# A change to a kernel

A Trainium2 kernel in raw Bass. Each change is traced through the code before it is run; then its result is given, and at the end why.

## The inputs

The reference program's inputs, by name, type and shape:

~~~text
L0_attn_a_x: float32 [32, 256, 128]
L0_attn_a_Wq: float32 [128, 128]
L0_attn_a_Wk: float32 [128, 128]
L0_attn_a_Wq2: float32 [128, 128]
L0_attn_a_Wk2: float32 [128, 128]
L0_attn_a_Wv: float32 [128, 128]
L0_attn_a_Wproj: float32 [128, 128]
L0_attn_b_W_charge: float32 [1, 128]
L0_attn_b_b_charge: float32 [1]
L0_attn_b_W_shell: float32 [64, 128]
L0_attn_b_b_shell: float32 [64]
L0_attn_b_omega: float32 [32, 64]
L0_attn_b_rff_bias: float32 [32]
L0_attn_b_W_combine: float32 [64, 320]
L0_attn_b_W_v: float32 [128, 128]
L0_attn_b_b_v: float32 [128]
L0_attn_b_W_out: float32 [128, 128]
L0_attn_b_b_out: float32 [128]
L0_attn_b_log_temp: float32 []
L0_ffn_centroids: float32 [8, 128]
L0_ffn_ln_g: float32 [128]
L0_ffn_ln_b: float32 [128]
L0_ffn_w1: float32 [8, 128, 512]
L0_ffn_b1: float32 [8, 512]
L0_ffn_w2: float32 [8, 512, 128]
L0_ffn_b2: float32 [8, 128]
~~~

## The kernel

This version passes the check below. Parts that the changes do not touch are left out, as marked.

~~~python
import math
from contextlib import ExitStack
import concourse.bass as bass
from concourse import mybir
F32 = mybir.dt.float32
BF16 = mybir.dt.bfloat16
I32 = mybir.dt.int32
U32 = mybir.dt.uint32
U16 = mybir.dt.uint16
ALU = mybir.AluOpType
ACT = mybir.ActivationFunctionType
AX = mybir.AxisListType
P = 128
D = 128
# ... lines 15 to 20 left out
E = 8
CAP = TOKENS // E
F = 512
FC = F // P
# ... lines 25 to 42 left out
class Chain:
    def __init__(self, eng, sem):
        self.eng, self.sem, self.n = eng, sem, 0
    def __call__(self, ins):
        self.n += 1
        ins.then_inc(self.sem, 1)
        self.eng.wait_ge(self.sem, self.n)
def phase(nc, body, *args):
    used = []
    def sem(name):
        used.append(nc.alloc_semaphore(name))
        return used[-1]
# ... lines 55 to 57 left out
def build(nc, d):
    with ExitStack() as whole:
        def keep(name, shape, dt=F32):
            return whole.enter_context(nc.sbuf_tensor(name, shape, dt))
        k = {
# ... lines 63 to 67 left out
            "high_key": keep("high_key", [P, E, TILES], U16),
            "low_key": keep("low_key", [P, E, TILES], U16),
# ... lines 70 to 96 left out
        k["scores"] = keep("scores", [P, E, TILES])
# ... lines 98 to 109 left out
def load_constants(sp, d, k, cent_cleared):
    sp.dma_start(k["gain"][:], d["L0_ffn_ln_g"].rearrange("(d a) -> d a", a=1)).then_inc(k["norm_consts"], 16)
    sp.dma_start(k["bias"][:], d["L0_ffn_ln_b"].rearrange("(d a) -> d a", a=1)).then_inc(k["norm_consts"], 16)
    sp.wait_ge(cent_cleared, 1)
    sp.dma_start(k["cent"][:, 0:E], d["centroids_t"]).then_inc(k["norm_consts"], 16)
    for name in ("digits", "weight", "before", "lanes", "place", "eighth"):
        sp.dma_start(k[name][:], d["c_" + name]).then_inc(k["consts"], 16)
    def wide(name, n):
        return d[name].rearrange("(a b) -> a b", a=1).broadcast_to([P, n])
    w_all, b_all = k["w_all"], k["b_all"]
    for dst, src in ((w_all[:, 0:SHELL], d["w_shell_t"]), (w_all[:, SHELL:SHELL + 1], d["w_charge_t"]),
# ... lines 121 to 125 left out
                     (k["temp"][:], d["L0_attn_b_log_temp"].broadcast_to([P, 1])), (k["decay"][:], d["c_decay"]),
                     (k["c_mag"][:], d["c_mag"]), (k["w_comb"][:], d["w_comb_pad"]), (k["w_out"][:], d["w_out_t"]),
                     (k["b_out"][:], wide("L0_attn_b_b_out", D)), (k["bar"][:], d["c_bar"]), (k["ident_b"][:], d["c_ident_b"])):
        sp.dma_start(dst, src).then_inc(k["b_consts"], 16)
def statistics(nc, sem, k, tag, twice=False):
    with ExitStack() as ctx:
        def sb(name, shape, dt=F32):
            return ctx.enter_context(nc.sbuf_tensor(f"{name}_{tag}", shape, dt))
# ... lines 134 to 144 left out
        with nc.Block() as block:
            @block.vector
            def _(dve):
                link = Chain(dve, step)
                link(dve.memset(eps[:], EPS))
                link(dve.tensor_tensor(moment[:], halves[:, :, 2], halves[:, :, 5], ALU.add))
                link(dve.tensor_tensor(gap[:], halves[:, :, 1], halves[:, :, 4], ALU.subtract))
# ... lines 152 to 171 left out
def attention_a(nc, sem, d, k):
# ... lines 173 to 176 left out
    GROUPS = [(0, 1, 0), (1, 1, 0), (0, 1, 1), (1, 1, 1), (0, 0, 0), (0, 0, 1)]
    LAG = 3
    DIAGONAL = [n for n, (keys, queries, half) in enumerate(GROUPS) if keys == queries]
# ... lines 180 to 184 left out
    with ExitStack() as ctx:
        def sb(name, shape, dt=F32):
            return ctx.enter_context(nc.sbuf_tensor(f"{name}_aa", shape, dt))
# ... lines 188 to 263 left out
        def at(n, count=1):
            return slice(n, n + count) if isinstance(n, int) else bass.ds(n, count)
        def later(g):
            return not isinstance(g, int) or g > 0
        with nc.Block() as block:
            @block.sync
            def _(sp):
                for q in range(SHARES):
                    part = slice(EDGES[q], EDGES[q + 1])
                    sp.dma_start(k["x"][:, part, :], x_dram[:, part, :]).then_inc(x_loaded[q], 16)
                load_constants(sp, d, k, cent_cleared)
            @block.gpsimd
            def _(pool):
# ... lines 277 to 285 left out
                def mask(g, n):
                    for b in range(2):
                        pool.wait_ge(patt_done, 2 * (STEPS * g + n) + b + 1)
                        pool.tensor_tensor(patt[n % LAG][:, b, :, :], patt[n % LAG][:, b, :, :], causal[:, None, :].broadcast_to([P, 4, P]),
# ... lines 290 to 302 left out
            def _(act):
# ... lines 304 to 313 left out
                def deviations(q):
                    part = slice(EDGES[q], EDGES[q + 1])
                    act.wait_ge(var_done, q + 1)
                    act.activation(std[:, part], var[:, part], ACT.Sqrt, bias=eps[:], scale=1.0 / D).then_inc(std_done, 1)
                def normalise(g):
# ... lines 319 to 322 left out
                    for t in range(PER):
                        n = PER * g + t
                        act.activation(xn[:, t, :], k["x"][:, at(n), :].rearrange("p a e -> p (a e)"), ACT.Identity,
                                       bias=k["shift"][:, at(n)], scale=k["rstd"][:, at(n)]).then_inc(xn_done, 1)
# ... lines 327 to 394 left out
            def _(dve):
                dve.memset(eps[:], EPS).then_inc(eps_set, 1)
                dve.memset(k["cent"][:], 0.0).then_inc(cent_cleared, 1)
                def variances(q):
                    part = slice(EDGES[q], EDGES[q + 1])
# ... lines 400 to 404 left out
                    dve.tensor_tensor(gap[:, part], means[:, :, 0], means[:, :, 1], ALU.subtract).then_inc(moments_done, 1)
# ... lines 406 to 411 left out
                def norms(q):
                    part = slice(EDGES[q], EDGES[q + 1])
# ... lines 414 to 422 left out
                def rotate(g, t):
# ... lines 424 to 427 left out
                    dve.tensor_tensor(straight[:, t, :, :], src, rope[:, t, 0, None, :].broadcast_to([P, 4 * H, DH]),
                                      ALU.mult).then_inc(terms_done, 1)
                    for a in range(2):
                        here, there = slice(a * DH // 2, (a + 1) * DH // 2), slice((1 - a) * DH // 2, (2 - a) * DH // 2)
                        dve.tensor_tensor(crossed[:, t, :, there], src[:, :, here], rope[:, t, 1, None, here].broadcast_to([P, 4 * H, DH // 2]),
# ... lines 433 to 442 left out
                def add_x(g):
                    dve.wait_ge(y_done, g + 1)
                    xs = k["x"][:, at(PER * g, PER), :]
# ... lines 446 to 448 left out
                    for t in range(PER):
                        dve.bn_stats(k["halves"][:, at(PER * g + t), :].rearrange("p a s -> p (a s)"),
                                     k["x"][:, at(PER * g + t), :].rearrange("p a e -> p (a e)")).then_inc(measured, 1)
# ... lines 452 to 474 left out
            def _(pe):
# ... lines 476 to 503 left out
                def turn_side(g, side):
# ... lines 505 to 507 left out
                    for half in range(HALVES):
                        for t in range(PER):
                            at_col = (half * PER + t) * P
                            mm = pe.transpose(p_turn[:, at_col:at_col + P], roped[:, t, side, half, :], k["ident"][:])
                    mm.then_inc(turned, 1)
                def scores(g, par, n):
                    keys, queries, half = GROUPS[n]
# ... lines 515 to 520 left out
                    for kind in range(KINDS):
                        for b in range(2):
                            rows = slice(32 * (2 * b + kind), 32 * (2 * b + kind) + 32)
# ... lines 524 to 526 left out
                            pe.matmul(out[:], k_t[par][rows, half, keys * P:(keys + 1) * P],
                                      q_t[par][rows, half, :, queries * P:(queries + 1) * P],
                                      start=True, stop=True).then_inc(second_done if kind else first_done, 1)
                def z(g, par, n):
                    keys, queries, half = GROUPS[n]
# ... lines 532 to 539 left out
                    for b in range(2):
                        for c in range(4):
                            h = 4 * (2 * half + b) + c
# ... lines 543 to 596 left out
def normalise_for_experts(nc, sem, d, k, norm_rows, layer):
# ... lines 598 to 600 left out
    with ExitStack() as ctx:
        def sb(name, shape, dt=F32):
            return ctx.enter_context(nc.sbuf_tensor(f"{name}_{tag}", shape, dt))
# ... lines 604 to 607 left out
        statistics(nc, sem, k, tag, twice=True)
# ... lines 609 to 615 left out
        flip = sb("flip", [P, E, TILES], I32)
        key = sb("key", [P, E, TILES], I32)
# ... lines 618 to 635 left out
        def at(n, count=1):
            return slice(n, n + count) if isinstance(n, int) else bass.ds(n, count)
        with nc.Block() as block:
            @block.sync
            def _(sp):
                for counter in (copied, scored, scores_copied, scores_turned, placed):
                    sp.sem_inc(counter, 2)
                for counter in stored:
                    sp.sem_inc(counter, ROOM)
                sp.sem_inc(turned, NB)
                def turn(g, b, i):
                    sp.wait_ge(norm_done, GROUP * g + GROUP)
                    sp.wait_ge(back_kept, g + 1)
                    sp.dma_start(rows[:, at(GROUP * g, GROUP), :], norm[b][:]).then_inc(stored[b], 16)
                plan(sp, turn)
                for counter in stored:
                    sp.wait_ge(counter, ROOM + 16 * (steps // NB))
            @block.gpsimd
            def _(pool):
# ... lines 655 to 662 left out
                pool.tensor_tensor(back[:, :, 1], k["shift"][:], moved[:], ALU.subtract).then_inc(back_step, 1)
                pool.wait_ge(back_step, 4)
                pool.wait_ge(cleared, NB)
                def turn(g, b, i):
                    pool.wait_ge(stored[b], ROOM + 16 * i)
                    pool.tensor_copy(norm[b][:, :, D:D + 2], back[:, at(GROUP * g, GROUP), :]).then_inc(back_kept, 1)
                plan(pool, turn)
            @block.vector
            def _(dve):
                def turn(g, b, i):
                    dve.wait_ge(stored[b], ROOM + 16 * i)
                    dve.wait_ge(turned, g + 1)
                    for j in range(GROUP):
                        n = GROUP * g + j
                        dve.tensor_scalar(norm[b][:, j, 0:D], k["x"][:, at(n), :].rearrange("p a e -> p (a e)"), k["rstd_2"][:, at(n)],
                                          k["shift_2"][:, at(n)], ALU.mult, ALU.add).then_inc(norm_done, 1)
                    if g >= NB:
                        place(g - NB, b)
                def place(g, par):
                    dve.wait_ge(scores_turned, g + 3)
                    dve.tensor_scalar(scores[:, :, at(GROUP * g, GROUP)], p_sct[par][:, 0:P].rearrange("p (j e) -> p e j", j=GROUP)[:, 0:E, :],
# ... lines 684 to 743 left out
def experts(nc, sem, d, k, norm_rows, ffn_rows, layer):
# ... lines 745 to 750 left out
    with ExitStack() as ctx:
        def sb(name, shape, dt=F32):
            return ctx.enter_context(nc.sbuf_tensor(f"{name}_{tag}", shape, dt))
        def ps(name):
            return ctx.enter_context(nc.psum_tensor(f"{name}_{tag}", [P, 512], F32))
        digits, weight, before = k["digits"], k["weight"], k["before"]
# ... lines 757 to 760 left out
        first_cand = sb("first_cand", [P, CANDS, WIDE], U16)
        avail = sb("avail", [P, TILES], BF16)
        high_of = sb("high_of", [P, TILES], U16)
        low_of = sb("low_of", [P, TILES], U16)
        cand = sb("cand", [P, CANDS, WIDE], U16)
        reach = sb("reach", [P, 2, CANDS, TILES // 2], BF16)
        count = sb("count", [P, CANDS])
        passed = sb("passed", [P, CANDS])
        found = sb("found", [P, 1])
        base = sb("base", [P, 1])
        high_limit = sb("high_limit", [P, 1])
        low_limit = sb("low_limit", [P, 1])
        higher = sb("higher", [P, TILES], BF16)
        level = sb("level", [P, TILES], BF16)
        ahead = sb("ahead", [P, 1])
        wanted = sb("wanted", [P, 1])
        above = sb("above", [P, TILES], BF16)
        equal = sb("equal", [P, TILES], BF16)
        total = sb("total", [P, TILES])
        sure = sb("sure", [P, 1])
        need = sb("need", [P, 1])
        rank = sb("rank", [P, TILES])
        within = sb("within", [P, TILES])
        chosen = [sb(f"chosen{i}", [P, TILES], BF16) for i in range(2)]
        upto = sb("upto", [P, TILES])
        order = sb("order", [P, TILES])
        slot = sb("slot", [P, TILES])
        slot_i = sb("slot_i", [P, TILES], I32)
        low = sb("low", [P, TILES], I32)
        high = sb("high", [P, TILES], I32)
        low_b = sb("low_b", [P, TILES], BF16)
        high_b = sb("high_b", [P, TILES], BF16)
        lane_of = sb("lane_of", [P, CHUNKS, LOW, per], BF16)
        sixteenth = sb("sixteenth", [P, HIGH, TILES], BF16)
        tile_is = sb("tile_is", [P, HIGH, TILES], BF16)
        tile_of = sb("tile_of", [P, 2, HIGH, TILES], BF16)
        quarters = sb("quarters", [P, LOW])
        fold = sb("fold", [P, 2, 2, SLOTS])
        tok_hi = sb("tok_hi", [P, SLOTS])
        index = [sb(f"index{i}", [P, SLOTS], U32) for i in range(4)]
# ... lines 801 to 811 stand in the diff
        p_list = ps("p_list")
        p_t = ps("p_t")
        p_h = [ps(f"p_h{i}") for i in range(2)]
        p_y = [ps(f"p_y{i}") for i in range(2)]
# ... lines 816 to 821 stand in the diff
        sv = sem(f"search_step_{tag}")
        lv = sem(f"list_step_{tag}")
        prefixed = sem(f"prefixed_{tag}")
        topped = sem(f"topped_{tag}")
        tops_counted = sem(f"tops_counted_{tag}")
        marked = sem(f"marked_{tag}")
        ranked = sem(f"ranked_{tag}")
        chosen_done = sem(f"chosen_{tag}")
        chosen_ranked = sem(f"chosen_ranked_{tag}")
        lanes_done = sem(f"lanes_done_{tag}")
        tiles_done = sem(f"tiles_done_{tag}")
        parts_done = sem(f"parts_done_{tag}")
        parts_copied = sem(f"parts_copied_{tag}")
        listed = sem(f"listed_{tag}")
        index_done = sem(f"index_done_{tag}")
        gathered = [sem(f"gathered{i}_{tag}") for i in range(2)]
        rt_done = sem(f"rows_turned_{tag}")
        rt_copied = sem(f"rows_t_copied_{tag}")
        up_done = sem(f"up_done_{tag}")
        gelu_done = sem(f"gelu_done_{tag}")
        down_done = sem(f"down_done_{tag}")
        y_copied = sem(f"y_copied_{tag}")
        scattered = [sem(f"scattered{i}_{tag}") for i in range(2)]
        wait_passed = sem(f"passed_{tag}")
        def plan(eng, turn):
            for e in range(E + 2):
                turn(e, e % 2, e // 2)
        def does(e):
            if not isinstance(e, int):
                return True, (e - 1,), True
            lists = () if e == 0 or e > E - 1 else (e - 1,) if e < E - 1 else (e - 1, e)
# ... lines 853 to 859 stand in the diff
        LIST_LINKS = 9
        with nc.Block() as block:
            @block.sync
            def _(sp):
                def turn(e, par, half):
                    if isinstance(e, int) and e >= E:
                        return
                    at = bass.ds(e, 1) if not isinstance(e, int) else slice(e, e + 1)
# ... lines 868 to 880 stand in the diff
                dve.wait_ge(consts, 16 * 6)
                dve.memset(ones[:], 1.0).then_inc(sv, 1)
                dve.memset(ones_f[:], 1.0).then_inc(sv, 1)
                dve.memset(avail[:], 1.0).then_inc(sv, 1)
                dve.tensor_copy(table[:], digits[:, HALF:PASSES, :, None].broadcast_to([P, HALF, CANDS, WIDE])).then_inc(sv, 1)
                dve.tensor_copy(first_cand[:], digits[:, HALF, :, None].broadcast_to([P, CANDS, WIDE])).then_inc(sv, 1)
                dve.tensor_copy(sixteenth[:, 0:SLOTS, :], eighth[:, 0:SLOTS, :]).then_inc(sv, 1)
                dve.tensor_scalar(sixteenth[:, SLOTS:HIGH, :], eighth[:, 0:SLOTS, :], float(SLOTS), None, ALU.add).then_inc(sv, 1)
# ... lines 889 to 897 stand in the diff
                    def link(ins):
                        done[0] += 1
                        ins.then_inc(lv, 1)
                        dve.wait_ge(lv, LIST_LINKS * l + done[0])
                    def slots():
                        dve.wait_ge(chosen_ranked, l + 1)
                        link(dve.tensor_tensor_scan(upto[:], ones_f[:], p_list[:, TILES:2 * TILES], 0.0, ALU.mult, ALU.add))
                        link(dve.tensor_tensor(order[:], upto[:], p_list[:, 0:TILES], ALU.add))
                        link(dve.scalar_tensor_tensor(slot[:], order[:], 1.0, chosen[par][:], ALU.add, ALU.mult))
                    def parts():
                        link(dve.tensor_scalar(slot_i[:], slot[:], -1.0, None, ALU.add))
                        dve.tensor_scalar(low[:], slot_i[:], LOW - 1, None, ALU.bitwise_and).then_inc(lv, 1)
                        done[0] += 1
                        link(dve.tensor_scalar(high[:], slot_i[:], 6, None, ALU.arith_shift_right))
                    def narrow():
                        dve.tensor_copy(low_b[:], low[:]).then_inc(lv, 1)
                        done[0] += 1
                        link(dve.tensor_copy(high_b[:], high[:]))
                    def tiles_are():
                        link(dve.tensor_tensor(tile_is[:], high_b[:, None, :].broadcast_to([P, HIGH, TILES]), sixteenth[:],
                                               ALU.is_equal))
                    def tiles():
                        if not isinstance(l, int) or l > 0:
                            dve.wait_ge(listed, l)
                        for kind in range(2):
                            dve.tensor_tensor(tile_of[:, kind, :, :], tile_is[:], place[:, kind * SLOTS, None, :].broadcast_to([P, HIGH, TILES]),
                                              ALU.mult).then_inc(tiles_done, 1)
                    def lane_chunk(c):
                        if c == 0 and (not isinstance(l, int) or l > 0):
                            dve.wait_ge(listed, l)
                        for n in (2 * c, 2 * c + 1):
                            dve.tensor_tensor(lane_of[:, n, :, :], low_b[:, None, n * per:(n + 1) * per].broadcast_to([P, LOW, per]),
                                              lanes[:, 0:LOW, :], ALU.is_equal).then_inc(lanes_done, 1)
                    def copy_parts():
                        dve.wait_ge(parts_done, l + 1)
                        dve.tensor_copy(quarters[:], p_part).then_inc(parts_copied, 1)
                    def result():
                        dve.wait_ge(listed, l + 1)
                        if l >= 4:
                            dve.wait_ge(scattered[l % 2], 16 * SLOTS * (l // 2 - 1))
# ... lines 938 to 942 left out
                def turn(e, par, half):
                    seek, lists, _ = does(e)
                    done = [0]
                    def link(ins):
                        done[0] += 1
                        ins.then_inc(sv, 1)
                        dve.wait_ge(sv, SETUP + SEARCH_LINKS * e + done[0])
                    def note(ins):
                        done[0] += 1
                        ins.then_inc(sv, 1)
                    def add_back(c, h):
# ... lines 954 to 956 left out
                        dve.tensor_tensor(half_rows, half_rows, p_y[h][:, :].rearrange("p (t n) -> p t n", n=D), ALU.add).then_inc(y_copied, 1)
                    if isinstance(e, int) and e >= E:
                        for c in (e - 3, e - 2) if e == E + 1 else (e - 3,):
# ... lines 960 to 962 left out
                    at = bass.ds(e, 1) if not isinstance(e, int) else slice(e, e + 1)
# ... lines 964 to 981 left out
                    low_key = k["low_key"][:, at, :].rearrange("p a n -> p (a n)")
                    link(dve.tensor_tensor(high_of[:], k["high_key"][:, at, :].rearrange("p a n -> p (a n)"), avail[:], ALU.mult))
                    for n in range(PASSES):
                        j, low = n % HALF, n >= HALF
                        c = (cand if j else first_cand)[:, :, None, :].broadcast_to([P, CANDS, TILES // 2 // WIDE, WIDE])
                        keys = low_of if low else high_of
                        for part in range(2):
                            mine = keys[:, part * TILES // 2:(part + 1) * TILES // 2].rearrange("p (a n w) -> p a n w", a=1, w=WIDE)
                            dve.tensor_tensor(reach[:, part, :, :].rearrange("p c (n w) -> p c n w", w=WIDE),
                                              mine.broadcast_to([P, CANDS, TILES // 2 // WIDE, WIDE]), c, ALU.is_ge).then_inc(reached, 1)
# ... lines 992 to 997 left out
                            link(dve.tensor_scalar(wanted[:], ahead[:], -1.0, float(CAP), ALU.mult, ALU.add))
                        for piece in windows[n]:
                            piece()
                        dve.wait_ge(counted, PASSES * e + n + 1)
                        link(dve.tensor_reduce(count[:], p_cnt[:, 0:SPAN * CANDS].rearrange("p (c n) -> p c n", c=CANDS), AX.X, ALU.add))
                        if j > 1:
                            dve.wait_ge(prefixed, PREFIXES * e + (HALF - 2) * (n // HALF) + j - 1)
                        link(dve.scalar_tensor_tensor(passed[:], count[:], wanted[:, 0:1] if low else float(CAP),
                                                      weight[:, HALF + j:HALF + j + 1].broadcast_to([P, CANDS]), ALU.is_ge, ALU.mult,
                                                      accum_out=(found if j else base)[:]))
                        if j == 0:
                            link(dve.tensor_scalar(cand[:], table[:, j + 1, :, :], base[:, 0:1], None, ALU.add))
                        elif j + 1 < HALF:
                            link(dve.tensor_scalar(cand[:], table[:, j + 1, :, :], base[:, 0:1], found[:, 0:1], ALU.add, ALU.add))
                        else:
                            link(dve.tensor_tensor((low_limit if low else high_limit)[:], base[:], found[:], ALU.add))
                        if n == HALF - 1:
                            dve.tensor_scalar(higher[:], high_of[:], high_limit[:, 0:1], None, ALU.is_gt).then_inc(topped, 1)
                            link(dve.scalar_tensor_tensor(low_of[:], high_of[:], high_limit[:, 0:1], low_key, ALU.is_equal, ALU.mult))
                    dve.scalar_tensor_tensor(equal[:], low_key, low_limit[:, 0:1], level[:], ALU.is_equal, ALU.mult).then_inc(marked, 1)
                    link(dve.scalar_tensor_tensor(above[:], low_of[:], low_limit[:, 0:1], higher[:], ALU.is_gt, ALU.add))
                    assert done[0] == MARK_LINKS, done
                    dve.wait_ge(ranked, e + 1)
                    link(dve.tensor_reduce(sure[:], p_rank[:, 2 * TILES:3 * TILES], AX.X, ALU.add))
                    link(dve.tensor_scalar(need[:], sure[:], -1.0, float(CAP), ALU.mult, ALU.add))
                    link(dve.tensor_tensor_scan(total[:], ones_f[:], p_rank[:, TILES:2 * TILES], 0.0, ALU.mult, ALU.add))
                    link(dve.tensor_tensor(rank[:], total[:], p_rank[:, 0:TILES], ALU.add))
                    link(dve.scalar_tensor_tensor(within[:], rank[:], need[:, 0:1], equal[:], ALU.is_lt, ALU.mult))
                    dve.tensor_tensor(chosen[par][:], within[:], above[:], ALU.add).then_inc(chosen_done, 1)
                    dve.wait_ge(chosen_done, e + 1)
                    link(dve.tensor_tensor(avail[:], avail[:], chosen[par][:], ALU.subtract))
                    assert done[0] == SEARCH_LINKS, done
                plan(dve, turn)
            @block.tensor
            def _(pe):
                pe.wait_ge(consts, 16 * 6)
                pe.wait_ge(sv, SETUP)
                def turn(e, par, half):
                    seek, lists, compute = does(e)
                    c = e - 2
                    rest = compute and (not isinstance(e, int) or c > 0)
# ... lines 1039 to 1045 stand in the diff
                            mm = pe.transpose(p_t[:, j * P:(j + 1) * P], rows[par][:, 4 * h + j, 0:D], k["ident"][:])
                        mm.then_inc(rt_done, 1)
                    def up(m):
                        f, h = m % FC, m // FC
                        pe.wait_ge(rt_copied, 2 * c + h + 1)
                        if m >= 2:
                            pe.wait_ge(gelu_done, 8 * c + m - 1)
                        pe.matmul(p_h[m % 2][:], w1[par][:, f:F:FC], rows_t[:, h * 512:(h + 1) * 512],
                                  start=True, stop=True).then_inc(up_done, 1)
                    def down(t, c=c, par=par):
# ... lines 1056 to 1062 stand in the diff
                        if t % 4 == 3:
                            mm.then_inc(down_done, 1)
                    def list_chunk(l, n):
                        pe.wait_ge(lanes_done, CHUNKS * l + 2 * n + 2)
                        if n == 0:
                            pe.wait_ge(tiles_done, 2 * l + 2)
                        for j in range(2 * per):
                            t = 2 * n * per + j
                            c = j % 4
                            mm = pe.matmul(p_part[32 * c:32 * c + 32, :], tile_of[:, :, :, t].rearrange("p k h -> p (k h)"),
                                           lane_of[:, t // per, :, t % per], start=(t < 4), stop=(t >= TILES - 4))
                        if n == CHUNKS // 2 - 1:
                            mm.then_inc(parts_done, 1)
                    def list_fold(l):
                        pe.wait_ge(parts_copied, l + 1)
                        for half in range(2):
                            mm = pe.matmul(p_idx[64 * half:64 * half + 64, :], quarters[:], fold[:, half, :, :].rearrange("p k s -> p (k s)"),
                                           start=True, stop=True)
                        mm.then_inc(listed, 1)
                    def rank_chosen(l, lpar):
                        pe.wait_ge(chosen_done, l + 1)
                        if not isinstance(l, int) or l > 0:
                            pe.wait_ge(index_done, 2 * l)
                        pe.matmul(p_list[:, 0:TILES], before[:], chosen[lpar][:], start=True, stop=True)
                        pe.matmul(p_list[:, TILES:2 * TILES], ones[:], chosen[lpar][:], start=True, stop=True).then_inc(chosen_ranked, 1)
                    pieces = [[] for _ in range(PASSES + 2)]
                    if compute:
                        pieces = [[], [], [], [lambda: turn_rows(0)], [lambda: turn_rows(1)], [lambda: up(0)], [lambda: up(1)],
                                  [lambda: up(2), lambda: up(3)], [lambda: up(4), lambda: up(5)], [lambda: up(6), lambda: up(7)]]
                    if rest:
                        late = [lambda t=t: down(t, c - 1, 1 - par) for t in range(SLOTS)]
                        for n, some in enumerate((late[0:2], late[2:4], late[4:6], late[6:7], late[7:8])):
                            pieces[n] = some + pieces[n]
                    if isinstance(e, int) and e == E + 1:
                        pieces.append([lambda t=t: down(t) for t in range(SLOTS)])
                    if not seek:
                        for n, piece in enumerate(sum(pieces, [])):
                            if lists and n == 4:
                                for q in range(CHUNKS // 2):
                                    list_chunk(E - 2, q)
                                list_fold(E - 2)
                            if lists and n == 5:
                                rank_chosen(E - 1, (E - 1) % 2)
                            if lists and n == 11:
                                for q in range(CHUNKS // 2):
                                    list_chunk(E - 1, q)
                                list_fold(E - 1)
# ... lines 1110 to 1117 left out
                        for q in range(TILES // SPAN):
                            if q % 2 == 0:
                                pe.wait_ge(reached, 2 * PASSES * e + 2 * n + q // 2 + 1)
                            mm = pe.matmul(p_cnt[:, 0:SPAN * CANDS], ones[:],
                                           reach[:, q // 2, :, (q % 2) * SPAN:(q % 2 + 1) * SPAN],
                                           start=(q == 0), stop=(q == TILES // SPAN - 1))
                        mm.then_inc(counted, 1)
                        for piece in pieces[n]:
                            piece()
                        if n == HALF - 1:
                            pe.wait_ge(topped, e + 1)
                            pe.matmul(p_rank[:, 3 * TILES:4 * TILES], ones[:], higher[:], start=True, stop=True).then_inc(tops_counted, 1)
                    pe.wait_ge(marked, e + 1)
                    pe.matmul(p_rank[:, 0:TILES], before[:], equal[:], start=True, stop=True)
                    pe.matmul(p_rank[:, TILES:2 * TILES], ones[:], equal[:], start=True, stop=True)
                    pe.wait_ge(sv, SETUP + SEARCH_LINKS * e + MARK_LINKS)
                    pe.matmul(p_rank[:, 2 * TILES:3 * TILES], ones[:], above[:], start=True, stop=True).then_inc(ranked, 1)
                    for piece in pieces[PASSES]:
                        piece()
                    rank_chosen(e, par)
                    for piece in pieces[PASSES + 1]:
                        piece()
                plan(pe, turn)
            @block.scalar
            def _(act):
                act.wait_ge(k["norm_consts"], 16 * 3)
                def turn(e, par, half):
                    _, _, compute = does(e)
                    if not compute:
                        return
                    c = e - 2
                    later = not isinstance(e, int) or c > 0
                    def copy_rows(h):
                        act.wait_ge(rt_done, 2 * c + h + 1)
                        if later:
                            act.wait_ge(up_done, 8 * c)
                        act.activation(rows_t[:, h * 512:(h + 1) * 512], p_t[:], ACT.Identity, bias=k["bias"][:, 0:1],
                                       scale=k["gain"][:, 0:1]).then_inc(rt_copied, 1)
                    def gelu(m):
                        f, h = m % FC, m // FC
# ... lines 1158 to 1164 stand in the diff
                        if c >= 2:
                            act.wait_ge(scattered[par], 16 * SLOTS * (c // 2))
                        for j in range(SLOTS):
                            act.activation(yb[par][:, j, :], rows[par][:, j, 0:D], ACT.Identity, bias=rows[par][:, j, D + 1:D + 2],
                                           scale=rows[par][:, j, D:D + 1]).then_inc(added_back, 1)
                    for h in range(2):
                        copy_rows(h)
                    for m in range(8):
                        gelu(m)
                    bring_back()
                plan(act, turn)
# ... lines 1176 to 1181 stand in the diff
                        pool.wait_ge(added_back, SLOTS * (l - 1))
                    wait_apart(pool, index_done, 2 * l + 2, wait_passed)
                    for j in range(SLOTS):
                        pool.indirect_dma_start(rows[lpar][:, j, :], None, norm_rows,
                                                bass.IndirectOffsetOnAxis(ap=list_of(l, lpar)[:, j:j + 1], axis=0)).then_inc(gathered[lpar], 16)
                def scatter(c, par, half, h):
                    part = slice(h * SLOTS // 2, (h + 1) * SLOTS // 2)
                    wait_apart(pool, y_copied, 2 * c + h + 1, wait_passed)
                    for j in range(part.start, part.stop):
                        pool.indirect_dma_start(ffn_rows, bass.IndirectOffsetOnAxis(ap=list_of(c, par)[:, j:j + 1], axis=0),
                                                yb[par][:, j, :], None).then_inc(scattered[par], 16)
                def turn(e, par, half):
                    _, lists, compute = does(e)
                    last = len(lists) > 1
                    for l in lists if last else ():
                        gather(l, l % 2)
                    if compute and (not isinstance(e, int) or e > 2):
                        for h in range(2):
                            scatter(e - 3, 1 - par, half, h)
                    if lists and not last:
                        gather(lists[0], 1 - par)
                    if isinstance(e, int) and e == E + 1:
                        for h in range(2):
                            scatter(e - 2, par, half, h)
                plan(pool, turn)
                for par in range(2):
                    pool.wait_ge(scattered[par], 16 * SLOTS * (E // 2))
def load_rows(nc, sem, k, rows_dram):
    steps = 8
    per = TILES // steps
    loaded = [sem(f"rows_loaded{g}") for g in range(steps)]
    measured = sem("rows_measured")
    rows = rows_dram.rearrange("(n p) d -> p n d", p=P)
    with nc.Block() as block:
        @block.sync
        def _(sp):
            for g in range(steps):
                sp.dma_start(k["x"][:, g * per:(g + 1) * per, :], rows[:, g * per:(g + 1) * per, :]).then_inc(loaded[g], 16)
        @block.vector
        def _(dve):
# ... lines 1222 to 1235 left out
def features(nc, d, k, sem, values, phases, powers, decay):
# ... lines 1237 to 1239 left out
    with ExitStack() as ctx:
        def sb(name, shape, dt=F32):
            return ctx.enter_context(nc.sbuf_tensor(f"{name}_fe", shape, dt))
# ... lines 1243 to 1286 left out
        def at(n, count=1):
            return slice(n, n + count) if isinstance(n, int) else bass.ds(n, count)
        with nc.Block() as block:
            @block.sync
            def _(sp):
                for counter in (*copied, *turned, *made, ss_done):
                    sp.sem_inc(counter, ROOM)
                sp.sem_inc(kept, ROOM + 4)
# ... lines 1295 to 1318 left out
            def _(act):
                link = Chain(act, ast)
# ... lines 1321 to 1325 left out
                def normalise(g, par, i):
                    act.wait_ge(turned[par], ROOM + i)
                    for j in range(GROUP):
                        n = GROUP * g + j
                        act.activation(a[par][:, j, :], k["x"][:, at(n), :].rearrange("p a e -> p (a e)"), ACT.Identity,
                                       bias=k["shift"][:, at(n)], scale=k["rstd"][:, at(n)]).then_inc(a_done, 1)
# ... lines 1332 to 1344 left out
                for n in range(2):
                    part = slice(n * TILES // 2, (n + 1) * TILES // 2)
# ... lines 1347 to 1351 left out
            def _(dve):
                link = Chain(dve, step)
# ... lines 1354 to 1363 left out
                def turn(g, par, i, more):
                    dve.wait_ge(made[par], ROOM + i + 1)
                    for half in range(2):
                        part = at(GROUP * g + 2 * half, 2)
                        src = p_f[par][half][:, :].rearrange("p (t w) -> p t w", t=2)
                        dve.tensor_tensor(feat[:, part, :], src[:, :, 0:FEAT],
                                          b_all[:, None, 0:FEAT].broadcast_to([P, 2, FEAT]), ALU.add).then_inc(kept, 1)
                        dve.tensor_tensor(values[:, part, :], src[:, :, FEAT:W],
                                          b_all[:, None, FEAT:W].broadcast_to([P, 2, D]), ALU.add).then_inc(kept, 1)
                    dve.wait_ge(kept, ROOM + 4 + 4 * g + 4)
                    shell = feat[:, at(GROUP * g, GROUP), 0:SHELL]
# ... lines 1375 to 1377 left out
                    dve.tensor_reduce(ss[:, at(GROUP * g, GROUP)], sq[:], AX.X, ALU.add).then_inc(ss_done, 1)
# ... lines 1379 to 1382 left out
                for n in range(2):
                    part = slice(n * TILES // 2, (n + 1) * TILES // 2)
                    link(dve.tensor_tensor(proj[:, part, :], feat[:, part, SHELL + 1:FEAT],
                                           ss[:, part, None].broadcast_to([P, TILES // 2, RFF]), ALU.mult))
                    link(dve.tensor_tensor(proj[:, part, :], proj[:, part, :], b_rff[:, None, :].broadcast_to([P, TILES // 2, RFF]), ALU.add))
                    link(dve.tensor_scalar(turns[:, part, :], proj[:, part, :], ROUND, None, ALU.add))
                    link(dve.scalar_tensor_tensor(proj[:, part, :], turns[:, part, :], ROUND, proj[:, part, :], ALU.subtract, ALU.subtract))
# ... lines 1390 to 1394 left out
                link(dve.tensor_tensor(powers[:], powers[:], c_mag[:, None, :].broadcast_to([P, TILES, NM]), ALU.mult))
def attend(nc, d, k, sem, values, phases, powers, decay):
    KC = 3
    with ExitStack() as ctx:
        def sb(name, shape, dt=F32):
            return ctx.enter_context(nc.sbuf_tensor(f"{name}_at", shape, dt))
# ... lines 1401 to 1424 left out
        p_y = ps("p_y")
# ... lines 1426 to 1456 left out
        def at(n, count=1):
            return slice(n, n + count) if isinstance(n, int) else bass.ds(n, count)
        with nc.Block() as block:
            @block.sync
            def _(sp):
                for counter in (tpt_copied, phi_copied, pt_copied, o_copied):
                    sp.sem_inc(counter, ROOM)
                for counter in (tpt_done, l_done, x_done, pt_done, y_done, s_done):
                    sp.sem_inc(counter, 2 * PER)
                for counter in (o_done, r_done):
                    sp.sem_inc(counter, 2)
            @block.gpsimd
            def _(pool):
# ... lines 1470 to 1473 left out
                def products(g, par):
                    pool.wait_ge(tpt_done, PER * (g + 1))
                    for t in range(PER):
                        tile = at(PER * g + t)
                        pool.tensor_tensor(tp[par][:, t, 0:NM * 2 * RFF].rearrange("p (m f) -> p m f", m=NM),
                                           phases[:, tile, :, :].rearrange("p a b c -> p a (b c)").broadcast_to([P, NM, 2 * RFF]),
                                           powers[:, tile, :].rearrange("p a m -> p m a").broadcast_to([P, NM, 2 * RFF]),
                                           ALU.mult).then_inc(tp_done, 1)
                def values_and_bias(g, par):
                    pool.wait_ge(o_done, g + 1)
                    pool.tensor_copy(v[par][:], values[:, at(PER * g, PER), :]).then_inc(v_done, 1)
                    pool.tensor_tensor(k["x"][:, at(PER * g, PER), :], k["x"][:, at(PER * g, PER), :],
                                       b_out[:, None, :].broadcast_to([P, PER, D]), ALU.add).then_inc(xb_done, 1)
# ... lines 1487 to 1496 left out
            def _(pe):
# ... lines 1498 to 1531 left out
                def output(g, par):
                    pe.wait_ge(o_copied, ROOM + g + 1)
                    pe.wait_ge(x_done, 2 * PER + 2 * g)
                    for t in range(PER):
                        mm = pe.matmul(p_y[:, t * D:(t + 1) * D], o_t[par][:, t * P:(t + 1) * P], w_out[:], start=True, stop=True)
# ... lines 1537 to 1555 left out
            def _(act):
# ... lines 1557 to 1565 left out
                def exponentials(g, par):
# ... lines 1567 to 1569 left out
                    for t in range(PER):
                        cols = slice(0, P) if t == 0 else slice(P, 384)
# ... lines 1572 to 1589 left out
            def _(dve):
# ... lines 1591 to 1601 left out
                def add(g, par):
# ... lines 1603 to 1607 left out
                    for t in range(PER):
                        xs = k["x"][:, at(PER * g + t), :].rearrange("p a e -> p (a e)")
                        dve.scalar_tensor_tensor(xs, p_y[:, t * D:(t + 1) * D], rmass[par][:, t:t + 1], xs,
                                                 ALU.mult, ALU.add).then_inc(x_done, 1)
                    for t in range(PER):
                        dve.wait_ge(x_done, 2 * PER + 2 * g + t + 1)
                        dve.bn_stats(k["halves"][:, at(PER * g + t), :].rearrange("p a s -> p (a s)"),
                                     k["x"][:, at(PER * g + t), :].rearrange("p a e -> p (a e)")).then_inc(measured, 1)
# ... lines 1616 to 1643 left out
def _constants():
    import numpy as np
    bfloat16 = mybir.dt.np(BF16)
# ... lines 1647 to 1661 left out
    c["c_lanes"] = np.broadcast_to(p[None, :, None], (P, P, 8)).astype(bfloat16)
# ... lines 1663 to 1666 left out
    c["c_eighth"] = np.broadcast_to(np.tile(np.arange(SLOTS), 2)[None, :, None], (P, 2 * SLOTS, TILES)).astype(bfloat16)
# ... lines 1668 to 1675 left out
_DIRECT = ["L0_attn_a_x", "L0_attn_b_b_charge", "L0_attn_b_W_shell", "L0_attn_b_b_shell", "L0_attn_b_rff_bias",
           "L0_attn_b_b_v", "L0_attn_b_b_out", "L0_ffn_ln_g", "L0_ffn_ln_b", "L0_ffn_w1", "L0_ffn_b1", "L0_ffn_w2",
           "L0_ffn_b2"]
# ... lines 1679 to 1693 left out
~~~

## The check

Each version is built for the chip and then run in the instruction-level simulator with its race detector on. The run must end, and the outputs must be finite and agree with the reference within bounds. A version can fail by a data race, a semaphore race, a deadlock, NaN or inf, wrong values, a read of memory that it has not written, or a refusal by the build. The simulator fills memory that was never written with NaN and refuses most reads of bytes that still belong to an earlier tile.

## Change 1, to the kernel above

~~~diff
--- before.py
+++ after.py
@@ -801,11 +801,15 @@
         w1 = [sb(f"w1_{i}", [P, F]) for i in range(2)]
         w2 = [sb(f"w2_{i}", [P, FC, D]) for i in range(2)]
         b1 = [sb(f"b1_{i}", [P, FC]) for i in range(2)]
-        b2 = [sb(f"b2_{i}", [P, D]) for i in range(2)]
+        b2_raw = sb("b2_raw", [P, E, D])
+        b2_high = sb("b2_high", [P, E, D], BF16)
+        b2_left = sb("b2_left", [P, E, D])
+        b2_mid = sb("b2_mid", [P, E, D], BF16)
+        b2_rows = sb("b2_rows", [P, E, D], BF16)
+        pick = sb("pick", [P, P], BF16)
         rows = [sb(f"rows{i}", [P, SLOTS, WIDTH]) for i in range(2)]
         rows_t = sb("rows_t", [P, CAP])
         hid = sb("hid", [P, FC, CAP])
-        first_row = sb("first_row", [P, P])
         yb = [sb(f"yb{i}", [P, SLOTS, D]) for i in range(2)]
         p_cnt = ps("p_cnt")
         p_rank = ps("p_rank")
@@ -816,6 +820,9 @@
         p_part = p_list[:, 2 * TILES:2 * TILES + LOW]
         p_idx = p_list[:, 2 * TILES + LOW:2 * TILES + LOW + 2 * SLOTS]
         added_back = sem(f"rows_back_{tag}")
+        b2_loaded = sem(f"b2_loaded_{tag}")
+        b2_step = sem(f"b2_step_{tag}")
+        b2_split = sem(f"b2_split_{tag}")
         wl = [sem(f"expert_loaded{i}_{tag}") for i in range(2)]
         reached = sem(f"reached_{tag}")
         counted = sem(f"counted_{tag}")
@@ -853,7 +860,7 @@
             return e < E - 1, lists, e >= 2
         def list_of(l, par):
             return index[l % 4]
-        SETUP = 11
+        SETUP = 9
         MARK_LINKS = 1 + 2 * PASSES + 2 * (HALF - 1) + 2 + 4 + 1
         SEARCH_LINKS = MARK_LINKS + 6
         PREFIXES = 2 * (HALF - 2)
@@ -868,13 +875,13 @@
                     w1_src = d["L0_ffn_w1"][at, :, :].rearrange("a p f -> (a p) f")
                     w2_src = d["L0_ffn_w2"][at, :, :].rearrange("a (p c) n -> (a p) c n", c=FC)
                     b1_src = d["L0_ffn_b1"][at, :].rearrange("a (p c) -> (a p) c", c=FC)
-                    b2_src = d["L0_ffn_b2"][at, :].broadcast_to([P, D])
                     if not isinstance(e, int) or e > 1:
                         sp.wait_ge(y_copied, 2 * e - 2)
                     sp.dma_start(w1[par][:], w1_src).then_inc(wl[par], 16)
                     sp.dma_start(w2[par][:], w2_src).then_inc(wl[par], 16)
                     sp.dma_start(b1[par][:], b1_src).then_inc(wl[par], 16)
-                    sp.dma_start(b2[par][:], b2_src).then_inc(wl[par], 16)
+                for row in (0, 32, 64):
+                    sp.dma_start(b2_raw[row:row + 1, :, :], d["L0_ffn_b2"].rearrange("(a e) n -> a e n", a=1)).then_inc(b2_loaded, 16)
                 plan(sp, turn)
             @block.vector
             def _(dve):
@@ -889,9 +896,6 @@
                 for half in range(2):
                     dve.tensor_reduce(fold[:, half, :, :], k["ident"][:].rearrange("p (c k h s) -> p h k s c", c=4, k=2, h=2)[:, half, :, :, :],
                                       AX.X, ALU.add).then_inc(sv, 1)
-                dve.memset(first_row[:], 0.0).then_inc(sv, 1)
-                dve.wait_ge(sv, SETUP - 1)
-                dve.memset(first_row[0:1, :], 1.0).then_inc(sv, 1)
                 dve.wait_ge(sv, SETUP)
                 def listing(l, par):
                     done = [0]
@@ -1039,7 +1043,7 @@
                     def turn_rows(h):
                         if h == 0:
                             pe.wait_ge(gathered[par], 16 * SLOTS * half)
-                            pe.wait_ge(wl[par], 64 * half)
+                            pe.wait_ge(wl[par], 48 * half)
                         if not isinstance(e, int) or c > 0 or h > 0:
                             pe.wait_ge(rt_copied, 2 * c + h)
                         for j in range(4):
@@ -1056,7 +1060,10 @@
                         pe.wait_ge(gelu_done, 8 * c + (4 if t < 4 else 8))
                         if t % 4 == 0 and (not isinstance(c, int) or c > 0):
                             pe.wait_ge(y_copied, 2 * c - 1 + t // 4)
-                        pe.matmul(p_y[t // 4][:, (t % 4) * D:(t % 4 + 1) * D], first_row[:], b2[par][:], start=True, stop=False)
+                        if t % 4 == 0:
+                            if c == 0 and t == 0:
+                                pe.wait_ge(b2_split, 3)
+                            pe.matmul(p_y[t // 4][:, :], pick[:], b2_rows[:, c, None, :].broadcast_to([P, 4, D]), start=True, stop=False)
                         for f in range(FC):
                             mm = pe.matmul(p_y[t // 4][:, (t % 4) * D:(t % 4 + 1) * D], hid[:, f, t * P:(t + 1) * P], w2[par][:, f, :],
                                            start=False, stop=(f == FC - 1))
@@ -1158,7 +1165,7 @@
                         act.wait_ge(up_done, 8 * c + m + 1)
                         if later:
                             act.wait_ge(down_done, 2 * c)
-                        act.wait_ge(wl[par], 64 * half)
+                        act.wait_ge(wl[par], 48 * half)
                         act.activation(hid[:, f, h * 512:(h + 1) * 512], p_h[m % 2][:], ACT.Gelu_apprx_tanh,
                                        bias=b1[par][:, f:f + 1]).then_inc(gelu_done, 1)
                     def bring_back():
@@ -1176,6 +1183,24 @@
             @block.gpsimd
             def _(pool):
                 pool.wait_ge(consts, 16 * 6)
+                pool.memset(pick[:], 0.0).then_inc(b2_step, 1)
+                pool.memset(b2_rows[:], 0.0).then_inc(b2_step, 1)
+                pool.wait_ge(b2_step, 2)
+                for row in (0, 32, 64):
+                    pool.memset(pick[row:row + 1, :], 1.0).then_inc(b2_step, 1)
+                pool.wait_ge(b2_loaded, 16 * 3)
+                one, two, three = slice(0, 1), slice(32, 33), slice(64, 65)
+                pool.tensor_copy(b2_rows[one, :, :], b2_raw[one, :, :]).then_inc(b2_split, 1)
+                for row in (two, three):
+                    pool.tensor_copy(b2_high[row, :, :], b2_raw[row, :, :]).then_inc(b2_step, 1)
+                pool.wait_ge(b2_step, 7)
+                for row in (two, three):
+                    pool.tensor_tensor(b2_left[row, :, :], b2_raw[row, :, :], b2_high[row, :, :], ALU.subtract).then_inc(b2_step, 1)
+                pool.wait_ge(b2_step, 9)
+                pool.tensor_copy(b2_rows[two, :, :], b2_left[two, :, :]).then_inc(b2_split, 1)
+                pool.tensor_copy(b2_mid[three, :, :], b2_left[three, :, :]).then_inc(b2_step, 1)
+                pool.wait_ge(b2_step, 10)
+                pool.tensor_tensor(b2_rows[three, :, :], b2_left[three, :, :], b2_mid[three, :, :], ALU.subtract).then_inc(b2_split, 1)
                 def gather(l, lpar):
                     if not isinstance(l, int) or l > 1:
                         pool.wait_ge(rt_done, 2 * l - 2)
~~~

### Trace

1. Hunks in order.
- Tiles: `b2` (two) and `first_row` go; `b2_raw`, `b2_high`, `b2_left`, `b2_mid`, `b2_rows`, `pick` arrive.
- Semaphores: `b2_loaded`, `b2_step`, `b2_split` arrive.
- `SETUP` goes from 11 to 9.
- Sync queue: the per-expert `b2` load goes; three one-row loads of the whole bias table are added.
- Vector: the `first_row` memsets and one wait go.
- PE `turn_rows`: the `wl` threshold goes from `64 * half` to `48 * half`.
- PE `down`: one bias matmul per PSUM bank replaces one per slot.
- Scalar `gelu`: the same `wl` threshold change.
- Pool: a setup sequence splits the bias into three bf16 parts.

2. Space. Per partition, the added bytes are 4096 + 2048 + 4096 + 2048 + 2048 + 256 = 14592, and the removed bytes are 1024 + 512 = 1536. Growth is 13056 bytes. The visible large tiles (`k["x"]` 32 KiB, `hid` 16 KiB, `lane_of` 8 KiB, `rows` and `yb` about 8 KiB each) are far below the roughly 208 KiB the Trainium skill's SBUF page calls usable. The whole total cannot be formed because some declarations are left out.

3. `SETUP`. Do nine increments remain? `ones`, `ones_f`, `avail`, `table`, `first_cand` and two for `sixteenth` make 7; the `fold` loop adds 2, giving 9. The old count was 9 + 2 for `first_row` = 11. The removed `dve.wait_ge(sv, SETUP - 1)` only ordered the two `first_row` memsets; `dve.wait_ge(sv, SETUP)` stays. The later links use `SETUP + SEARCH_LINKS * e + done[0]`, so they shift together.

4. Sync loads. Does the new `for row` loop run per turn? Its indentation is that of `def turn`, so it runs once, before `plan(sp, turn)`, with no wait in front. Three DMAs give `b2_loaded` 48, and the pool waits for `16 * 3`, the full total, so no partial count can satisfy it. Destination `b2_raw[row:row + 1, :, :]` is [1, 8, 128] and the source rearranged is [1, 8, 128].

5. `wl`. Three loads remain per expert, 48 increments. Turn e=2 computes c=0 with half=1: threshold 48, the loads of expert 0. Turn e=5 (c=3, par 1, half 2): threshold 96, experts 1 and 3. Turn e=9 (c=7, half 4): 192, experts 1, 3, 5 and 7. The second load into a slot still waits `y_copied` at `2 * e - 2`, which for e=2 is 2, both halves of expert 0. Both visible readers of `wl` were changed, so the thresholds agree.

6. Pool counting. The memsets of `pick` and `b2_rows` bring `b2_step` to 2, waited. Three row memsets of `pick` bring 5, two copies into `b2_high` bring 7, waited; two subtractions bring 9, waited; `b2_mid` brings 10, waited. Each threshold equals everything issued so far, so no subset of increments can meet it. `b2_split` gets exactly 3 increments, and the PE waits for 3.

7. Pool data. Is any unwritten byte read?
- Row 0: `b2_rows` takes bf16 of `b2_raw` row 0, loaded.
- Rows 32 and 64: `b2_high` is written from loaded `b2_raw` rows, then `b2_left = b2_raw - b2_high` on those same rows after 7.
- Row 32 of `b2_rows` takes `b2_left` row 32 after 9. Row 64 takes `b2_left - b2_mid` after 10, with `b2_mid` row 64 written before.

No read touches another row of the partly filled tiles. The GPSIMD page warns that consecutive Pool instructions are not a barrier between cores; the dependent ones have semaphore waits between them.

8. Pool operands. All are SBUF: the two full memsets start at 0, and the rest are single rows starting at 0, 32 and 64, with matching input and output rows. The engine's list includes memset, copy and elementwise work, and the element-size alignment holds for bf16 and fp32. The bf16 results are elementwise roundings, not reductions.

9. Value of the bias. `pick` is 1 on rows 0, 32 and 64 and 0 elsewhere; `b2_rows` is zero elsewhere. So `pick.T @ b2_rows` gives, in every output partition, high + bf16(left) + (left − mid), which rebuilds the fp32 bias up to a tiny residue. All 128 contraction rows are written, so no NaN enters through a zero weight.

10. PE ordering of `pick` and `b2_rows`. The wait is `if c == 0 and t == 0: pe.wait_ge(b2_split, 3)`. Is that the first use? `plan` in this function is a Python `range(E + 2)`, so c is an int. The first `down` calls come at e=3 through `late`, with c - 1 = 0 and t = 0, so the wait precedes the first bias matmul. Does it cover `pick`? Its memsets count in `b2_step`, which the pool waited to 10 before issuing the last `b2_split` increment. Neither tile is written afterwards, so later experts need no new wait.

11. PSUM. `p_y` is [P, 512] fp32, one bank. At t=0 the bias matmul with `start=True` writes all 512 columns of bank 0, the moving operand being [P, 4, 128] with a repeated dimension. Then t=0..3 each add four matmuls with `start=False` to their own 128 columns. Does a later start wipe a partial sum? At t=4 the start goes to `p_y[1]`, another bank. At t=1..3 there is no start, so on the chip the bits of those columns, set at t=0, stay set and addition follows; the PSUM page states exactly this use of `first_mm`. Other matmuls run between the `late` pieces but target `p_cnt`, `p_rank`, `p_list`, `p_t` and `p_h`, all separate bank-sized tensors.

12. Overwriting unread results. The full-bank write now reaches columns of slots 1 to 3 at t%4==0. It follows `pe.wait_ge(y_copied, 2 * c - 1 + t // 4)`: c=1, t=0 needs 1, the vector's add from `p_y[0]`; c=1, t=4 needs 2; c=7, t=4 needs 14. The vector's read finishes before the bank is rewritten, and `down_done` still fires at t=3 and t=7.

13. Operand shape. A flat output with a three-dimensional moving operand also appears as `p_cnt[:, 0:SPAN * CANDS]` with `reach[:, q // 2, :, ...]`. The column count here is 4 · 128 = 512, equal to the limit. Both operands are bf16, and the following fp32 matmuls accumulate into the same fp32 bank, where the bits are per column whatever the input type.

14. Hang. The pool's setup waits only on `consts`, its own steps and three unconditional loads, then goes on to `gather(0)`. The PE's new wait depends on nothing that the PE produces. No cycle forms.

15. Weighing. No fault was found. The riskiest new access is the PE read of `pick` and `b2_rows`, closed by `pe.wait_ge(b2_split, 3)` after the pool's `pool.wait_ge(b2_step, 10)`; next is the bank-wide start, closed by the `y_copied` wait. The remaining doubt is a builder rule or space not visible in the printed lines. A pass is expected.

Verdict before the run: it passes the check (chance of passing: 88 in 100).

### Result

The version failed with a data race.

~~~text
RaceCondition: Serialization hazard (Pool instruction with Q7 core 0 reading SBUF partitions 64-79 then Pool instruction with Q7 core 4 reading SBUF partitions 64-79): the earlier instruction is Pool instruction #365 and engine Pool is only synchronized with Pool instructions through #364 when the current instruction issues; two Q7 cores both reading, or both writing, the same 16 SBUF partitions at the same time can corrupt data and hang the Pool engine (seen on trn2 hardware). Make the Pool engine wait for the earlier instruction's completion before it issues the current one.
Earlier instruction:
I-7631 :  PL TensorTensor wait:S[b2_step_e0]>=10 out=[dt.bfloat16@b2_rows_e0_set+65536:[[1024, 1], [1, 1024]]] in=[dt.float32@b2_left_e0_set+65536:[[1024, 1], [1, 1024]], dt.bfloat16@b2_mid_e0_set+65536:[[1024, 1], [1, 1024]]] op=AluOpType.subtract  update:S[b2_split_e0]++1
Current instruction:
I-7636 :  PL DMACopy out=[dt.float32@rows0_e0_set:[[1152, 128], [1, 144]]] in=[dt.float32@norm_rows_set:[[144, 8192], [1, 144]], dt.uint32@index0_e0_set:[[8, 128], [1, 1]], R[Pool_last_index_7634]] queue=qPoolDynamic mode=Copy oob_is_err=True cce_op=AluOpType.bypass single_packet=False ant_dge_precooked=False  update:S[gathered0_e0]+=16
~~~

## Why change 1 failed

Another version passed the same check. Against the failing version (the hunks that bear on the fault; one other is left out):

~~~diff
--- before.py
+++ after.py
@@ -861,6 +860,7 @@
         def list_of(l, par):
             return index[l % 4]
         SETUP = 9
+        SPLITS = 13
         MARK_LINKS = 1 + 2 * PASSES + 2 * (HALF - 1) + 2 + 4 + 1
         SEARCH_LINKS = MARK_LINKS + 6
         PREFIXES = 2 * (HALF - 2)
@@ -1062,11 +1062,11 @@
                             pe.wait_ge(y_copied, 2 * c - 1 + t // 4)
                         if t % 4 == 0:
                             if c == 0 and t == 0:
-                                pe.wait_ge(b2_split, 3)
+                                pe.wait_ge(b2_split, SPLITS)
                             pe.matmul(p_y[t // 4][:, :], pick[:], b2_rows[:, c, None, :].broadcast_to([P, 4, D]), start=True, stop=False)
                         for f in range(FC):
                             mm = pe.matmul(p_y[t // 4][:, (t % 4) * D:(t % 4 + 1) * D], hid[:, f, t * P:(t + 1) * P], w2[par][:, f, :],
-                                           start=False, stop=(f == FC - 1))
+                                           start=False, stop=(t % 4 == 3 and f == FC - 1))
                         if t % 4 == 3:
                             mm.then_inc(down_done, 1)
                     def list_chunk(l, n):
@@ -1183,24 +1183,19 @@
             @block.gpsimd
             def _(pool):
                 pool.wait_ge(consts, 16 * 6)
-                pool.memset(pick[:], 0.0).then_inc(b2_step, 1)
-                pool.memset(b2_rows[:], 0.0).then_inc(b2_step, 1)
-                pool.wait_ge(b2_step, 2)
+                link = Chain(pool, b2_split)
+                link(pool.memset(pick[:], 0.0))
+                link(pool.memset(b2_rows[:], 0.0))
                 for row in (0, 32, 64):
-                    pool.memset(pick[row:row + 1, :], 1.0).then_inc(b2_step, 1)
+                    link(pool.memset(pick[row:row + 1, :], 1.0))
                 pool.wait_ge(b2_loaded, 16 * 3)
                 one, two, three = slice(0, 1), slice(32, 33), slice(64, 65)
-                pool.tensor_copy(b2_rows[one, :, :], b2_raw[one, :, :]).then_inc(b2_split, 1)
-                for row in (two, three):
-                    pool.tensor_copy(b2_high[row, :, :], b2_raw[row, :, :]).then_inc(b2_step, 1)
-                pool.wait_ge(b2_step, 7)
-                for row in (two, three):
-                    pool.tensor_tensor(b2_left[row, :, :], b2_raw[row, :, :], b2_high[row, :, :], ALU.subtract).then_inc(b2_step, 1)
-                pool.wait_ge(b2_step, 9)
-                pool.tensor_copy(b2_rows[two, :, :], b2_left[two, :, :]).then_inc(b2_split, 1)
-                pool.tensor_copy(b2_mid[three, :, :], b2_left[three, :, :]).then_inc(b2_step, 1)
-                pool.wait_ge(b2_step, 10)
-                pool.tensor_tensor(b2_rows[three, :, :], b2_left[three, :, :], b2_mid[three, :, :], ALU.subtract).then_inc(b2_split, 1)
+                link(pool.tensor_copy(b2_rows[one, :, :], b2_raw[one, :, :]))
+                for row, out in ((two, b2_rows), (three, b2_mid)):
+                    link(pool.tensor_copy(b2_high[row, :, :], b2_raw[row, :, :]))
+                    link(pool.tensor_tensor(b2_left[row, :, :], b2_raw[row, :, :], b2_high[row, :, :], ALU.subtract))
+                    link(pool.tensor_copy(out[row, :, :], b2_left[row, :, :]))
+                link(pool.tensor_tensor(b2_rows[three, :, :], b2_left[three, :, :], b2_mid[three, :, :], ALU.subtract))
                 def gather(l, lpar):
                     if not isinstance(l, int) or l > 1:
                         pool.wait_ge(rt_done, 2 * l - 2)
~~~

The pool's last split instruction, `pool.tensor_tensor(b2_rows[three, :, :], b2_left[three, :, :], b2_mid[three, :, :], ALU.subtract).then_inc(b2_split, 1)`, is I-7631, Pool #365. Its operands start at partition 64, so Q7 core 0 serves partitions 64-79. The pool's last own wait, `b2_step` at 10, covers only #364. The increment of `b2_split` is awaited by the PE alone, at the first `down` of turn 3.

The pool then runs `gather(0, ...)`. Before I-7636 stands only `wait_apart(pool, index_done, 2 * l + 2, wait_passed)`, a wait on the listing of expert 0, which depends on nothing of `b2_split`. That indirect DMA reads `index0` on 128 partitions from 0, so core 4 reads 64-79. Nothing orders core 0 and core 4 on the same 16 partitions.

The deciding rule is the message's: two Q7 cores must not both read, or both write, the same 16 partitions at once. The bytes are different tensors, so no data dependence shows it.

The repair chains every step with `Chain(pool, b2_split)`: 2 + 3 + 1 + 6 + 1 = 13 links, equal to `SPLITS`. The pool now waits for the last subtract before any gather, a cure. The `stop=` edit is not needed for it.

The hazard is real on trn2, where by the message it can corrupt data and hang the Pool engine; whether the two overlap, given the long search before `index_done`, is not run.

The trace in hindsight. Step 7 stopped short at "the dependent ones have semaphore waits between them", which is true of data dependence. It assumed that only a Pool instruction reading what another core wrote needs a wait, and so checked the setup sequence for data dependence alone. Two accesses by different cores of one group of 16 partitions were never asked about.

Step 14 passed the very place, "then goes on to `gather(0)`", testing it only for a hang. Step 6's counts hold, but they show it: `b2_step` stops at 10 before the last subtract, and `b2_split` has no pool wait. Setting the start partition 64 of the input `b2_left[three, :, :]` beside the 128-partition `list_of(l, lpar)[:, j:j + 1]`, which is read too, would have given core 0 against core 4.

In the original kernel the gather lines stood with no Pool compute instruction before them in that block, only `pool.wait_ge(consts, 16 * 6)`, so no such pair existed there. The recounted sums in steps 2, 3, 5 and 6 stand. Step 15 weighed only the PE read and the bank-wide start, so its "A pass is expected" was wrong.

To carry over. When Pool compute work on a slice starting at a partition other than 0 is added before a Pool instruction that covers more partitions, work out which Q7 core serves each group of 16 and check that the pool itself waits for the last such instruction, even when the tensors differ and another engine already waits.
